# A change to a kernel

A Trainium2 kernel in Tile. Each change is traced through the code before it is run; then its result is given, and at the end why.

## The inputs

The reference program's inputs, by name, type and shape:

~~~text
x: float32 [4096, 512]
adj: int32 [4096, 4096]
L0_gnn_W: float32 [8, 512, 64]
L0_gnn_a: float32 [8, 128, 1]
L1_gnn_W1: float32 [8, 512, 64]
L1_gnn_a1: float32 [8, 128]
L1_gnn_Wo: float32 [512, 512]
L1_gnn_ao: float32 [1024]
L1_gnn_lin1_w: float32 [512, 1024]
L1_gnn_lin1_b: float32 [1024]
L1_gnn_lin2_w: float32 [1024, 512]
L1_gnn_lin2_b: float32 [512]
~~~

## The kernel

This version passes the check below. Parts that the changes do not touch are left out, as marked.

~~~python
import heapq
import math
from contextlib import ExitStack
import concourse.bass as bass
import concourse.tile as tile
from concourse import mybir
from concourse.bass import ts
from concourse.masks import make_identity
from concourse._compat import with_exitstack
F32 = mybir.dt.float32
BF16 = mybir.dt.bfloat16
I32 = mybir.dt.int32
# ... lines 13 to 15 left out
OP = mybir.AluOpType
# ... lines 17 to 19 left out
P = 128
N = 4096
F = 512
NT = N // P
NB = 512
NBLK = N // NB
NJ = NB // P
FC = F // P
G = 2
MG = 8
HID = 1024
HC = HID // P
# ... lines 32 to 35 left out
HS = 8
# ... lines 37 to 39 left out
GB = 7
KW = 512
FAR = -1e30
WIDE = 21
GT = 4
HW = N // 2
MORE = 4
# ... lines 47 to 49 left out
def tail(lam, k):
# ... lines 51 to 53 left out
    total = 0.0
# ... lines 55 to 58 left out
class Part:
    def __init__(self, t, lo, hi, last):
        self.t, self.lo, self.hi, self.last = t, lo, hi, last
# ... lines 62 to 65 left out
        self.more = MORE if self.folds else 0
        self.top = HW if self.folds else hi
        j = lo
        while j < self.top:
            lim = min(self.top, (j // 1024 + 1) * 1024)
            lam, k = 0.0, j
            while k < lim:
                more = lam + rate(top, k) + (rate(top, k + HW) if self.folds else 0.0)
# ... lines 74 to 93 left out
        self.off = self.n - self.chunks[1]
# ... lines 95 to 137 left out
):
    nc = tc.nc
    st0 = Stage("l0", 8, 64, dest_first=False)
    st1 = Stage("l1", 8, 64, dest_first=True)
    st2 = Stage("l2", 1, 512, dest_first=True)
    const = ctx.enter_context(tc.tile_pool(name="const", bufs=1))
# ... lines 144 to 165 left out
    def load_projection(pool, st, w, a):
        hs, dm = st.heads, st.dim
        w_sb = pool.tile([P, FC, hs, dm], F32, name=f"w_{st.name}")
        for c in range(FC):
            nc.sync.dma_start(w_sb[:, c], w[:, ts(c, P), :].rearrange("k f o -> f k o"))
        wa = pool.tile([P, FC, 2, hs], F32, name=f"wa_{st.name}")
        with tc.tile_pool(name=f"wload_{st.name}", bufs=2) as wp:
            for side in range(2):
                ab = wp.tile([P, hs, dm], F32, name="ab")
                nc.sync.dma_start(ab, a[:, ts(side, dm)].partition_broadcast(P))
                at = side if st.dest_first else 1 - side
                for c in range(FC):
                    prod = wp.tile([P, hs, dm], F32, name="prod")
                    nc.vector.tensor_mul(prod, w_sb[:, c], ab)
                    nc.vector.tensor_reduce(wa[:, c, at, :], prod, AX.X, OP.add)
        return w_sb, wa
# ... lines 182 to 202 left out
    def to_rows(sb, ps, cols, rows, hs):
        flat = cols.rearrange("p h t -> p (h t)")
        total = hs * NT
        for lo in range(0, total, P):
# ... lines 207 to 212 left out
    def row_shifts(st, first):
        hs = st.heads
        with tc.tile_pool(name=f"mx_{st.name}", bufs=1) as big, tc.tile_pool(
            name=f"mx2_{st.name}", bufs=2
        ) as sb, tc.tile_pool(name=f"mxp_{st.name}", bufs=2, space=PSUM) as ps:
# ... lines 218 to 265 left out
    def column_sums(pool, ps, st, hsb):
        w = st.heads * st.width
        cs = pool.tile([P, w], F32, name="cs")
        step = w if w <= 512 else w // 2
        for lo in range(0, w, step):
# ... lines 271 to 278 left out
        tiles = []
# ... lines 280 to 336 left out
    def heads_attention(st, first, nxt, proj_of, finish):
        hs, dm, w = st.heads, st.dim, st.width
        with ExitStack() as pools:
# ... lines 340 to 344 left out
            ps = pools.enter_context(tc.tile_pool(name=f"ps_{st.name}", bufs=1, space=PSUM))
            hsb = load_h(big, st)
            cs = column_sums(big, ps, st, hsb).rearrange("p (h w) -> p h w", h=hs)
            for b in range(NBLK):
# ... lines 349 to 368 left out
                for j in range(NJ):
                    nj = num[:, j]
                    none = sb.tile([P, hs], F32, name="none")
# ... lines 372 to 390 left out
        tiles = [o[:, j, :] for j in range(NJ)]
# ... lines 392 to 397 left out
    with tc.tile_pool(name="pre1", bufs=1) as big, tc.tile_pool(name="pre", bufs=3) as sb, \
            tc.tile_pool(name="prep", bufs=2, space=PSUM) as ps:
# ... lines 400 to 404 left out
    row_shifts(st0, first=True)
# ... lines 406 to 410 left out
    with tc.tile_pool(name="big_l2", bufs=1) as big, tc.tile_pool(name="sb_l2", bufs=2) as sb, \
            tc.tile_pool(name="wk_l2", bufs=2) as wk, \
            tc.tile_pool(name="acc_l2", bufs=1, space=PSUM) as pacc, \
            tc.tile_pool(name="ps_l2", bufs=1, space=PSUM) as ps:
# ... lines 415 to 434 left out
        cs = big.tile([P, FC], F32, name="cs")
        nc.vector.tensor_copy(cs, pcs)
        for b in range(NBLK):
            masks = load_mask(sb, None, b, False)
            acc = [pacc.tile([P, NB], F32, name=f"acc{c}") for c in range(FC)]
            total = sb.tile([P, G, NB], F32, name="total")
# ... lines 441 to 454 left out
            none = sb.tile([P, NB], F32, name="none")
# ... lines 456 to 508 left out
):
    nc = tc.nc
    pts = parts()
    for n, p in enumerate(pts):
        p.first = sum(q.n for q in pts[:n])
        p.at = sum(q.blocks for q in pts[:n])
    total = sum(p.n for p in pts)
    blocks_ = sum(p.blocks for p in pts)
    most = max(p.blocks for p in pts)
    longest = max(p.n for p in pts)
    kmax = max(p.k + p.more for p in pts)
    widest = max(sum(p.n for p in pts if p.t == t) for t in range(NT))
    const = ctx.enter_context(tc.tile_pool(name="sconst", bufs=1))
# ... lines 522 to 528 left out
    nc.vector.tensor_scalar(half_b, ident, 0.5, None, op0=OP.mult)
# ... lines 530 to 532 left out
    nc.gpsimd.memset(share, 1.0 / N)
# ... lines 534 to 536 left out
    nc.gpsimd.iota(iota_n, [[1, P]], base=0, channel_multiplier=0, allow_small_or_imprecise_dtypes=True)
# ... lines 538 to 541 left out
    idx = const.tile([P, total], I32, name="idx")
    nl = const.tile([P, total], F32, name="nl")
    hole = const.tile([P, total, 3], BF16, name="hole")
    nc.gpsimd.memset(hole, 0.0)
    s1 = const.tile([P, blocks_ * P], BF16, name="s1")
    class Stage2:
        def __init__(self, name, heads, dim, dest_first):
# ... lines 549 to 551 left out
            self.wide = HF + heads
            self.table = dram.tile([N + 1, self.row], F32, name=f"table_{name}")
# ... lines 554 to 556 left out
    st0 = Stage2("t0", 8, 64, dest_first=False)
    st1 = Stage2("t1", 8, 64, dest_first=True)
    st2 = Stage2("t2", 1, 512, dest_first=True)
    x1_d = dram.tile([N, F], F32, name="sx1_d")
    def load_projection(pool, sb, st, w, a):
        hs, dm = st.heads, st.dim
        st.w = pool.tile([P, FC, 2, st.wide], F32, name=f"sw_{st.name}")
        for c in range(FC):
            for j in range(2):
                mine = st.w[:, c, j, :HF]
                if hs > 1:
                    nc.sync.dma_start(
                        mine.rearrange("p (k o) -> p k o", o=dm),
                        w[ts(j, hs // 2), ts(c, P), :].rearrange("k f o -> f k o"),
                    )
                else:
                    nc.sync.dma_start(mine, w[0, ts(c, P), ts(j, HF)])
        def products(side, c, ab):
            prod = sb.tile([P, 2, HF], F32, name="sprod")
            nc.gpsimd.tensor_mul(
                prod, st.w[:, c, :, :HF], ab.rearrange("p h d -> p (h d)").rearrange("p (j f) -> p j f", j=2)
            )
            return lambda: sums(side, c, prod)
        def sums(side, c, prod):
            d = (side == 1) == st.dest_first
            if hs > 1:
                at = HF if d else HF + hs // 2
                nc.vector.tensor_reduce(
                    st.w[:, c, :, at : at + hs // 2],
                    prod.rearrange("p j (h d) -> p j h d", d=dm), AX.X, OP.add,
                )
            else:
                nc.vector.tensor_reduce(st.w[:, c, int(d), HF:], prod, AX.XY, OP.add)
        abs_ = []
        for side in range(2):
            ab = sb.tile([P, 8 * 64], F32, name="sab", bufs=2).rearrange("p (h d) -> p h d", d=dm)
            nc.sync.dma_start(ab, a[:, ts(side, dm)].partition_broadcast(P))
            abs_.append(ab)
        return [lambda side=side, c=c: products(side, c, abs_[side]) for c in range(FC) for side in range(2)]
    def turn_in(sb, ps, st, src, t):
        pt = ps.tile([P, FC, P], F32, name="pt", tag="ph")
        for c in range(FC):
            nc.tensor.transpose(pt[:, c, :], src[:, ts(c, P)], ident)
# ... lines 600 to 605 left out
    def project_half(ps, st, columns, j, n=P):
        ph = ps.tile([P, st.wide], F32, name="ph")
# ... lines 608 to 612 left out
    def part_out(st, hrow, ph, j, t, n=P):
        hs = st.heads
        part = HF + hs // 2 if hs > 1 else HF + j
        at = j * st.part if hs > 1 else 1 + j * HF
        nc.scalar.copy(hrow[:n, at : at + part], ph[:n, :part])
        if t < NT:
            m = hs // 2 if hs > 1 else 1 - j
            if m:
                nc.scalar.copy(st.s[:, t, j * m : (j + 1) * m], ph[:, st.wide - m :])
    def project_out(sb, st, halves, t, n=P):
# ... lines 623 to 632 left out
        if t < NT:
            for j, ph in enumerate(halves):
                m = hs // 2 if hs > 1 else 1 - j
                if m:
                    nc.scalar.copy(st.s[:, t, j * m : (j + 1) * m], ph[:, st.wide - m :])
    def split_s(sb, st, lo, n):
        shape = [P, n, 2, st.heads]
        s2 = sb.tile([P, 8, 2, HS], F32, name="s2")[:, :n, :, : st.heads]
        nc.vector.tensor_tensor(
# ... lines 642 to 644 left out
            op=OP.mult,
# ... lines 646 to 658 left out
    def mean_of_all_but(pool, ps, st, t):
        rest = pool.tile([P, 2, FC], F32, name="rest_mean")
        for i, (lo, hi) in enumerate(((0, t), (t + 1, NT))):
            if lo < hi:
                nc.vector.tensor_reduce(rest[:, i], st.xparts[:, :, lo:hi], AX.X, OP.add)
            else:
                nc.vector.memset(rest[:, i], 0.0)
        nc.vector.tensor_add(rest[:, 0], rest[:, 0], rest[:, 1])
        nc.vector.tensor_scalar_mul(rest[:, 0], rest[:, 0], 1.0 / N)
        halves = project_in(ps, st, lambda c: rest[:, 0, c : c + 1], 1)
# ... lines 669 to 673 left out
            at = j * st.part if st.heads > 1 else 1 + j * HF
            nc.scalar.copy(mrow[:, at : at + part], ph[:1, :part])
        return mrow
    def finish_mean(ps, st, mrow):
        lo = 0 if st.heads > 1 else 1
        mid = st.row // 2
        for a, b in ((lo, mid), (mid, st.row)):
            pm = ps.tile([P, st.wide], F32, name="ph")
            nc.tensor.matmul(pm[:1, : b - a], share, st.hrow[:, a:b], start=True, stop=True)
            nc.vector.tensor_add(mrow[:, a:b], mrow[:, a:b], pm[:1, : b - a])
        nc.sync.dma_start(st.table[N : N + 1, :], mrow)
    def edge_constants(big):
        frac = big.tile([P, KW], BF16, name="frac")
        nc.gpsimd.memset(frac, 0.0)
        nc.gpsimd.iota(frac[0:1, :], [[1, KW // 64], [0, 64]], base=0, channel_multiplier=0, allow_small_or_imprecise_dtypes=True)
# ... lines 689 to 708 stand in the diff
        own = big.tile([P, 2], F32, name="own_f")
        nc.gpsimd.iota(own, [[0, 2]], base=0, channel_multiplier=1, allow_small_or_imprecise_dtypes=True)
        nc.gpsimd.memset(own[:, 1:2], -1.0)
        own_b = big.tile([P, kmax + 2], BF16, name="own_b")
        nc.gpsimd.memset(own_b, 0.0)
        nc.gpsimd.tensor_copy(own_b[:, kmax:], own)
        before = big.tile([P, P], F32, name="before")
        nc.gpsimd.memset(before, 1.0)
        nc.gpsimd.affine_select(
            before, before, pattern=[[1, P]], compare_op=OP.is_gt, fill=0.0, base=0, channel_multiplier=-1
        )
        nc.gpsimd.memset(before[:HN, HN:], 0.0)
        after = big.tile([P, P], F32, name="after")
        nc.gpsimd.memset(after, -1.0)
        nc.gpsimd.affine_select(
            after, after, pattern=[[-1, P]], compare_op=OP.is_ge, fill=0.0, base=0, channel_multiplier=1
        )
        nc.gpsimd.tensor_copy(before[HN:, HN:], after[HN:, HN:])
        values = {}
        for i, (key, value) in enumerate((
            (8192.0, -8192.0), (2048.0, -2048.0), ("under", 2.0**-12 - 1.0), ("two", -2.0), ("half", -0.5),
        )):
            values[key] = big.tile([P, 1], F32, name=f"value{i}")
            nc.gpsimd.memset(values[key], value)
        def by_parts(name, of, rows=slice(0, P), rest=None):
            out_ = big.tile([P, len(pts)], F32, name=name)
            if rest is not None:
                nc.gpsimd.memset(out_, rest)
            v = 0
            while v < len(pts):
                e = v
                while e < len(pts) and of(pts[e]) == of(pts[v]):
                    e += 1
                nc.gpsimd.memset(out_[rows, v:e], float(of(pts[v])))
# ... lines 743 to 745 left out
        mids = by_parts("mids", lambda p: 1.0 - 2 * p.chunks[1] * P, others, 1.0)
        ends_at = by_parts("ends_at", lambda p: -p.n * P, others, 0.0)
        folded = next(v for v, p in enumerate(pts) if p.more)
        assert all(p.more == MORE for p in pts[folded:])
        nc.gpsimd.tensor_scalar(ends_at[:, folded:], ends_at[:, folded:], -MORE / 2, None, op0=OP.add)
        rooms = {
# ... lines 752 to 754 left out
        nc.gpsimd.memset(rooms["n"][HN:], 4.0 * N * longest)
        return frac, places, iota_e, iota_k, row1, own_b, before, values, mids, ends_at, rooms
    class Clock:
        def __init__(self):
            self.now, self.due, self.count, self.spare, self.idle = 0.0, [], 0, 0.0, []
        def later(self, delay, fn, *args):
            self.count += 1
            heapq.heappush(self.due, (self.now + delay, self.count, fn, args))
        def tick(self, cost):
            end = self.now + cost
            self.spare = min(self.spare + 1.2 * cost, 3.0)
            while True:
                if self.due and self.due[0][0] <= end:
                    at, _, fn, args = heapq.heappop(self.due)
                    self.now = max(self.now, at)
                    fn(*args)
                elif self.idle and self.spare > 0 and self.idle[0][0] <= end:
                    at, cost_, fn, args = self.idle.pop(0)
                    self.now = max(self.now, at)
                    self.spare -= cost_
                    fn(*args)
                else:
# ... lines 777 to 783 stand in the diff
        counts = big.tile([P, nv], F32, name="counts")
        middles = big.tile([P, nv], F32, name="middles")
# ... lines 786 to 791 stand in the diff
        while heavy or light:
            turns_ += heavy[:1] + light[:2]
            heavy, light = heavy[1:], light[2:]
        assert sorted(turns_) == list(range(nv))
        tiles = []
        for v in turns_:
            if pts[v].t not in tiles:
                tiles.append(pts[v].t)
        windows = []
        for v in turns_:
            p = pts[v]
            for w0_ in range(p.lo // 1024 * 1024, p.top, 1024):
                windows.append((v, w0_, max(w0_, p.lo), min(w0_ + 1024, p.top)))
        raws, sgs, keys = {}, {}, {}
        def load(t, h, pieces=1):
            raw = sb.tile([P, HW], I32, name="raw", bufs=4)
            w = HW // pieces
            for i in range(pieces):
                nc.sync.dma_start(raw[:, ts(i, w)], adj[ts(t, P), h * HW + i * w : h * HW + (i + 1) * w])
            raws[t, h] = raw
        def sign(t, h, pieces=1):
            raw = raws.pop((t, h))
            name, bufs = ("sg0", 1) if t == 0 else ("sg", 4)
            sg = sgs[t, h] = sb.tile([P, HW], BF16, name=name, bufs=bufs)
            w = HW // pieces
            for i in range(pieces):
                nc.scalar.activation(sg[:, ts(i, w)], raw[:, ts(i, w)], AF.Sign, bias=values["half"])
            if stream:
                load(*stream.pop(0))
        def fill(i):
# ... lines 822 to 825 left out
            for j in [a] + list(range((a // KW + 1) * KW, b, KW)):
                e, w = min(b, (j // KW + 1) * KW), j // KW
                out_ = key[:, j - w0_ : e - w0_]
                if pts[v].folds:
                    ways = [(half_b, sgs[pts[v].t, 0]), (ident_b, sgs[pts[v].t, 1])]
                    w += N // KW
                else:
                    ways = [(half_b, sgs[pts[v].t, j // HW])]
                for i_, (of, sg) in enumerate(ways):
                    nc.tensor.matmul(out_, of, sg[:, j % HW : j % HW + e - j], start=(i_ == 0), stop=False)
                nc.tensor.matmul(out_, places[:, w], frac[:, j % KW : j % KW + e - j], start=False, stop=True)
            clock.spare -= (1.29 if pts[v].folds else 0.86) * (b - a) / 1024
        def front(v, lst):
            p = pts[v]
            k, more = p.k, p.more
            wide = k + more
            qs = sb.tile([P, kmax + 1], F32, name="qs", bufs=3)[:, : wide + 1]
            off = ends_at[:, v : v + 1]
            signs = sb.tile([P, kmax], BF16, name="signs")[:, :wide]
            balance = sb.tile([P, 2], F32, name="balance")
            if more:
                nc.scalar.activation(lst[:, :more], lst[:, more : 2 * more], AF.Identity, bias=values["two"])
            nc.scalar.activation(signs, lst, AF.Sign, bias=values["under"], accum_out=balance[:, 0:1])
            if more:
                nc.scalar.activation(
                    signs[:, :more], lst[:, :more], AF.Sign, bias=values["under"], accum_out=balance[:, 1:2]
                )
            scale = 2048.0 if more else 8192.0
            nc.scalar.activation(qs[:, :wide], lst, AF.Identity, bias=values[scale], scale=scale)
            deg = sb.tile([P, 1], F32, name="deg")
            nc.gpsimd.tensor_scalar(deg, balance[:, 0:1], 0.5, wide / 2, op0=OP.mult, op1=OP.add)
            sum_ = deg
            if p.lo > 0:
                nc.gpsimd.tensor_add(degsum, degsum, deg)
# ... lines 860 to 867 stand in the diff
                nc.gpsimd.tensor_copy(counts[:, v : v + 1], deg)
            lim = sb.tile([P, 2], F32, name="lim", bufs=3)
            nc.gpsimd.tensor_sub(lim[:, 0:1], mids[:, v : v + 1], counts[:, v : v + 1])
            nc.gpsimd.tensor_mul(lim[:, 1:2], counts[:, v : v + 1], counts[:, v : v + 1])
            if more:
                off = sb.tile([P, 1], F32, name="off")
                nc.gpsimd.tensor_scalar(
                    off, balance[:, 1:2], -0.5, ends_at[:, v : v + 1], op0=OP.mult, op1=OP.add
                )
                both = sb.tile([P, 4], F32, name="both")[:, :more]
# ... lines 878 to 884 stand in the diff
            if more:
                nc.gpsimd.tensor_copy(over[:, 1:3, v], lst[:, more - 1 : more + k : k])
            else:
# ... lines 888 to 893 stand in the diff
            nc.tensor.matmul(prs, before, counts[:, v : v + 1], start=True, stop=True)
            clock.spare -= 0.3
            nc.scalar.activation(middles[:, v : v + 1], prs, AF.Identity, bias=lim[:, 0:1], scale=-2.0)
            nc.scalar.activation(qs[:, k:], prs, AF.Identity, bias=off, scale=-1.0)
            wide = p.blocks * P
# ... lines 899 to 905 stand in the diff
            shape = [P, 2, k + 1]
            nc.gpsimd.tensor_mul(q2, qs[:, None, :].to_broadcast(shape), half[:, :, None].to_broadcast(shape))
            nc.scalar.copy(rhs[:, :, : k + 1], q2)
# ... lines 909 to 917 stand in the diff
                using.append(1)
                back(*waiting.pop(0))
        def back(v, rhs, rest, lo, per):
            p = pts[v]
            k, c0, nch = p.k + p.more, p.first, p.n
            m = min(per, nch - lo)
            pl = ps.tile([P, m, k + 2], F32, name="pl")
            nc.tensor.matmul(
                pl, ident_b, own_b[:, None, kmax - k :].to_broadcast([P, m, k + 2]), start=True, stop=False
            )
            last = None
            for block, groups, chunks in blocks_in(p, lo, m):
                for of, w in ((rhs, k + 2), (rest, k + 1)):
                    if last:
                        nc.tensor.matmul(*last, start=False, stop=False)
                    clock.spare -= 0.11
                    last = pl[:, chunks, :w], s1[:, ts(p.at + block, P)], of[:, groups, :w]
# ... lines 935 to 946 stand in the diff
            p = pts[v]
# ... lines 948 to 954 stand in the diff
                nc.vector.tensor_tensor(
                    sel, iota_k[:, lo : lo + m, MORE - p.more : MORE + p.k], pl[:, :, k : k + 1].to_broadcast(shape), op=OP.is_equal
                )
                yield cost
                nc.vector.tensor_tensor(sel, sel, pl[:, :, :k], op=OP.mult)
                yield cost
                nc.vector.tensor_reduce(src, sel, AX.X, OP.add)
# ... lines 962 to 983 stand in the diff
            if cost is not None:
                side.append(one)
                clock.tick(cost)
        def maxima(v, cand):
            p, at, chains = pts[v], 0, []
            def chain(part, n_, r, at):
                for q in range(r):
                    nc.vector.max(out=cand[:, at + 8 * q : at + 8 * q + 8], in_=part)
                    yield 0.07 + n_ / 960
                    if q < r - 1:
                        left = sb.tile([P, 224], F32, name="left", bufs=3)[:, :n_]
                        nc.vector.match_replace(
                            out=left, in_to_replace=cand[:, at + 8 * q : at + 8 * q + 8], in_values=part, imm_value=-1.0
                        )
                        part = left
                        yield 0.13 + n_ / 960
            while done[0] < len(windows) and windows[done[0]][0] == v:
# ... lines 1001 to 1004 left out
                for j, n_, r in p.segs:
                    if a <= j < b:
                        todo.append(chain(key[:, j - w0_ : j - w0_ + n_], n_, r, at))
                        at += 8 * r
                while todo:
                    for one in todo[:2]:
                        cost = next(one, None)
                        if cost is None:
                            todo.remove(one)
                        else:
                            yield cost
# ... lines 1016 to 1019 left out
                while signed and signed[0][0] <= i + 2:
                    sign(*signed.pop(0)[1:])
        def rounds(n, v, cand):
            p = pts[v]
            k, more = p.k, p.more
            size = cand.shape[1]
            r8 = 8 * p.segs[0][2]
            skip = sum(n_ <= r8 for _, n_, _ in p.segs)
            last = cand.rearrange("p (s e) -> p s e", e=r8)[:, skip:, r8 - 1]
            nc.vector.tensor_reduce(over[:, 0, v : v + 1], last, AX.X, OP.max)
            yield 0.1
            lst_ = sb.tile([P, kmax], F32, name="lst", bufs=4)[:, : more + k]
            lst = lst_[:, more:]
            for q in range(k // 8):
                nc.vector.max(out=lst[:, ts(q, 8)], in_=cand)
                yield 0.07 + size / 960
                if q < k // 8 - 1:
                    nc.vector.match_replace(
                        out=cand, in_to_replace=lst[:, ts(q, 8)], in_values=cand, imm_value=-1.0
                    )
# ... lines 1040 to 1045 stand in the diff
        for g, (v, _, a, _) in enumerate(windows):
            for h in range(2) if pts[v].folds else [a // HW]:
                if (pts[v].t, h) not in [x[1:] for x in signed]:
                    signed.append((g + (pts[v].t == 0 and h == 1), pts[v].t, h))
        stream = [x[1:] for x in signed]
        t0_ = tiles[0]
        for t, h in [stream.pop(0) for _ in range(2)]:
            raws[t, h] = sb.tile([P, HW], I32, name="raw", bufs=4)
            sgs[t, h] = sb.tile([P, HW], BF16, name="sg", bufs=4)
        for i in range(HW // KW):
            for h in range(2):
                nc.sync.dma_start(
                    raws[t0_, h][:, ts(i, KW)], adj[ts(t0_, P), h * HW + i * KW : h * HW + (i + 1) * KW]
                )
        for i in range(HW // KW):
            for h in range(2):
                nc.scalar.activation(
# ... lines 1063 to 1071 stand in the diff
        fill(1)
        for n, v in enumerate(turns_):
            p = pts[v]
            size = sum(8 * r for _, _, r in p.segs)
            tag, bufs = ("cand0", 1) if p.t == 0 else ("candl", 1) if size > 128 else ("cand", 3)
            while len(lists) > 2 or any((pts[q].t == 0) == (p.t == 0) and sum(8 * r for _, _, r in pts[q].segs) > 128 for q in lists if size > 128):
                step()
            cand = sb.tile([P, size], F32, name="cand", bufs=bufs, tag=tag)
            for cost in maxima(v, cand):
                clock.tick(cost)
                if side:
                    step()
            lists.append(v)
            side.append(rounds(n, v, cand))
        while side or clock.due or clock.idle:
            if side:
                step()
# ... lines 1089 to 1094 stand in the diff
        nc.vector.tensor_scalar(over[:, 4], starts, 1.5, None, op0=OP.is_gt)
        worst = big.tile([P, 2], F32, name="worst")
        nc.vector.tensor_reduce(worst[:, 0:1], over, AX.XY, OP.max)
        nc.vector.tensor_scalar(worst[:, 0:1], worst[:, 0:1], 1.0, None, op0=OP.is_ge)
        pt = ps.tile([P, nv], F32, name="pt_n", tag="small")
        nc.tensor.matmul(pt[:1], ones, counts, start=True, stop=True)
        full = big.tile([1, nv], F32, name="full")
        nc.vector.tensor_tensor(full, pt[:1], rooms["all"][:1], op=OP.is_gt)
        nc.vector.memset(worst[:, 1:2], 0.0)
        nc.vector.tensor_reduce(worst[:1, 1:2], full, AX.X, OP.max)
        nc.vector.tensor_add(worst[:, 0:1], worst[:, 0:1], worst[:, 1:2])
        pf = ps.tile([P, 1], F32, name="prs", tag="small")
        nc.tensor.matmul(pf[:1], worst[:, 0:1], ones, start=True, stop=True)
        nc.vector.tensor_copy(flag, pf[:1])
    def blocks_in(p, lo, m):
        out = []
        for i in range(p.blocks):
            mine = [(g, c - lo) for g, c in enumerate((i, p.off + i)) if i < p.chunks[g] and lo <= c < lo + m]
            if len(mine) == 2:
                out.append((i, slice(0, 2), slice(mine[0][1], mine[1][1] + 1, p.off)))
            elif mine:
                g, c = mine[0]
                out.append((i, slice(g, g + 1), slice(c, c + 1)))
        return out
    class Unit:
        def __init__(self, t, runs, slots):
# ... lines 1121 to 1123 left out
            self.first = self.last = False
        def cut(self, m):
# ... lines 1126 to 1128 left out
            one.first, two.last = self.first, self.last
            return [one, two]
        def pick(self, a, base=0):
            at = 0
            for first, n in self.runs:
                yield slice(at, at + n), a[:, first - base : first - base + n]
                at += n
    def units_of(order):
        units = []
        for t in order:
            own = [
                Unit(t, [(p.first + i, n) for i, n in runs], slots)
                for p in pts if p.t == t for runs, *slots in p.units()
            ]
            own[0].first = own[-1].last = True
            units += own
        return units
    def parts_of(t):
        return [p for p in pts if p.t == t]
    most_slots = max(len(u.slots[0]) + len(u.slots[1]) for u in units_of(range(NT)))
    class Attention:
# ... lines 1150 to 1152 left out
        def gather(self, u):
            u.g = self.gp()
            for k, c in enumerate(u.chunks):
                nc.gpsimd.indirect_dma_start(
# ... lines 1157 to 1159 left out
                    in_offset=bass.IndirectOffsetOnAxis(ap=idx[:, c : c + 1], axis=0),
                    bounds_check=N,
                    oob_is_err=False,
                )
        def spread(self, t):
            st, hs = self.st, self.st.heads
            base, n = parts_of(t)[0].first, sum(p.n for p in parts_of(t))
            wide = n > WIDE
            for name, of in (("s", self.s), ("ls", self.ls)):
                of[t] = self.wk.tile(
                    [P, widest if wide else WIDE, hs], F32, name=f"{name}{hs}",
                    tag=f"{name}w" if wide else name, bufs=1 if wide else 3,
                )[:, :n]
            def scores(p, lo):
                pss = self.ps.tile([P, 20, 3, hs], F32, name="pss")
                m = min(20, p.n - lo)
                nc.tensor.matmul(
                    pss[:, :m], ident_b,
                    hole[:, p.first + lo : p.first + lo + m, :, None].to_broadcast([P, m, 3, hs]),
# ... lines 1179 to 1188 left out
                return p.first - base + lo, pss[:, :m]
# ... lines 1190 to 1196 left out
            last = scores(*cuts[-1])
            def rest():
                collect(*last)
                flat = self.s[t].rearrange("p m h -> p (m h)")
                nc.vector.scalar_tensor_tensor(
                    self.ls[t].rearrange("p m h -> p (m h)"), flat, ALPHA, flat, op0=OP.mult, op1=OP.max
                )
            return rest
        def weights(self, u):
            hs, base = self.st.heads, parts_of(u.t)[0].first
# ... lines 1207 to 1213 left out
            for at, s in u.pick(self.s[u.t], base):
                nc.vector.tensor_add(zd[:, at], by(s), d[:, at])
            nc.vector.scalar_tensor_tensor(z, z, ALPHA, z, op0=OP.mult, op1=OP.max)
            for at, ls in u.pick(self.ls[u.t], base):
# ... lines 1218 to 1225 left out
        def add(self, u):
            hs, n = self.st.heads, u.n
            if u.first:
                self.acc[u.t] = self.pacc.tile([P, 2, F], F32, name="acc")
                left = [sum(p.chunks[h] for p in pts if p.t == u.t) for h in range(2)]
                self.seen[u.t] = [0, 0], left
            sm = self.wk.tile([P, most_slots, HN], F32, name="sm")
            node = {k: nl[:, c : c + 1] for k, c in enumerate(u.chunks)}
            seen, left = self.seen[u.t]
            todo, at = [], 0
            for g, slots in enumerate(u.slots):
                of_g = iota_n[:, g * HN : (g + 1) * HN]
                if hs > 1 and slots:
                    k, n_ = slots[0], len(slots)
                    c = u.chunks[k]
                    assert u.chunks[k : k + n_] == list(range(c, c + n_))
                    shape = [P, n_, HN]
                    nc.vector.tensor_tensor(
                        sm[:, at : at + n_],
                        of_g[:, None, :].to_broadcast(shape),
                        nl[:, c : c + n_, None].to_broadcast(shape),
                        op=OP.is_equal,
                    )
                for i, k in enumerate(slots):
                    if hs == 1:
                        nc.vector.tensor_scalar(
                            sm[:, at + i], of_g, node[k], u.w[:, k], op0=OP.is_equal, op1=OP.mult
                        )
                    seen[g] += 1
                    todo.append((i, g, k, at + i, seen[g] == 1, seen[g] == left[g]))
# ... lines 1256 to 1286 left out
        def normal(self, sb, t):
            o = sb.tile([P, F], F32, name="o")
            acc, rd = self.acc.pop(t), self.den.pop(t)
            if self.st.heads > 1:
                shape = [P, 2, HS // 2, DM]
                nc.vector.tensor_tensor(
# ... lines 1293 to 1295 left out
                    op=OP.mult,
                )
            else:
                nc.vector.tensor_scalar(
                    o.rearrange("p (j f) -> p j f", j=2), acc[:, :, 1 : HF + 1], rd, None, op0=OP.mult
# ... lines 1301 to 1307 left out
    def layernorm(sb, y):
# ... lines 1309 to 1316 left out
        def rest():
            nc.vector.scalar_tensor_tensor(lg, mv[:, 1:2], EPS, r, op0=OP.add, op1=OP.mult)
            nc.vector.scalar_tensor_tensor(lg, lg, -0.5, r, op0=OP.mult, op1=OP.mult)
            nc.vector.scalar_tensor_tensor(r, lg, 1.5, r, op0=OP.add, op1=OP.mult)
            nc.vector.tensor_scalar(y, y, mv[:, 0:1], r, op0=OP.subtract, op1=OP.mult)
        return rest
    def heads_layer(gp, wk, sb, pp, st, nxt, fetch, finish, clear):
        many = [t for i in range(8) for t in (1 + i, NT // 2 - 1 - i)][: NT // 2 - 1]
        order = [t for pair in zip(range(NT - 1, NT // 2, -1), many) for t in pair] + [NT // 2, 0]
        assert sorted(order) == list(range(NT))
        units = units_of(order)
        units[-1:] = units[-1].cut(units[-1].n - 2)
        with tc.tile_pool(name=f"ha_{st.name}", bufs=2, space=PSUM, reuse_waits="tile") as pacc, \
                tc.tile_pool(name=f"hp_{st.name}", bufs=1, space=PSUM, reuse_waits="tile") as one, \
                tc.tile_pool(name=f"hq_{st.name}", bufs=2, space=PSUM, reuse_waits="tile") as ps, \
# ... lines 1332 to 1348 left out
            def norm(t, o, rest):
                rest()
# ... lines 1351 to 1354 left out
            def rows(t, halves):
# ... lines 1356 to 1358 left out
                return (split, lo) if out_.issuperset(range(lo, lo + 8)) else None
            def split(lo):
                split_s(pp, nxt, lo, 8)
            def run(of):
                for way in list(ways):
                    if way[0] is of:
                        ways.remove(way)
                        nxt_ = of(*way[1:])
                        if nxt_:
                            ways.append(nxt_)
            ways, out_ = [], set()
            for i, u in enumerate(units):
# ... lines 1371 to 1386 left out
                if u.first and pos > 0:
                    ways.append((divide, order[pos - 1]))
# ... lines 1389 to 1391 left out
            ways.append((divide, order[-1]))
            while ways:
# ... lines 1394 to 1398 left out
    late = layers.enter_context(tc.tile_pool(name="late", bufs=1, side="right"))
    with ExitStack() as pools:
        big = pools.enter_context(tc.tile_pool(name="eb", bufs=1))
        sb = pools.enter_context(tc.tile_pool(name="es", bufs=2))
        ps = pools.enter_context(tc.tile_pool(name="ep", bufs=1, space=PSUM))
# ... lines 1404 to 1406 left out
        constants = edge_constants(big)
        clock = Clock()
        xsum = big.tile([P, F], F32, name="xsum")
        def weigh(steps, gap, lag):
            for i, make in enumerate(steps):
                clock.later(i * gap, lambda make=make: clock.later(lag, make()))
        xrs = {}
        def ask0(t):
# ... lines 1415 to 1417 left out
        def turn0(t):
# ... lines 1419 to 1428 left out
            ask0(t + 2)
            clock.idle.append((clock.now + 2.0, 1.95, half0, (t, xt, 0)))
        def half0(t, xt, j):
            ph = project_half(pp, st0, lambda c: xt[:, c, :], j)
            clock.later(1.5, out0, t, ph, j)
            if j == 0:
                clock.idle.append((clock.now + 0.5, 1.95, half0, (t, xt, 1)))
        def out0(t, ph, j):
            if j == 0:
                clock.hrow = sb.tile([P, F + HS], F32, name="hrow")
            part_out(st0, clock.hrow, ph, j, t)
            if j == 0:
                return
            nc.sync.dma_start(st0.table[ts(t, P), :], clock.hrow)
            if t % 8 == 7:
                clock.later(0.5, split_s, sb, st0, t - 7, 8)
            if t == NT - 1:
                clock.later(2.0, project_mean, sb, pp, st0, xsum)
            else:
# ... lines 1448 to 1458 stand in the diff
            if n == 22:
                steps = load_projection(late, sb, st2, wo, ao)
                clock.later(20.0, weigh, steps, 4.0, 3.0)
        find_edges(big, sb, ps, pk, constants, clock, between)
    keep = ctx.enter_context(tc.tile_pool(name="lk", bufs=GT, reuse_waits="tile"))
    wk = ctx.enter_context(tc.tile_pool(name="lw", bufs=3, reuse_waits="tile"))
    sb = ctx.enter_context(tc.tile_pool(name="ls", bufs=2, reuse_waits="tile"))
    pp = layers.enter_context(tc.tile_pool(name="lp", bufs=2, side="right", reuse_waits="tile"))
    more = layers.enter_context(tc.tile_pool(name="lg", bufs=GB - GT, side="right", reuse_waits="tile"))
    turns = [0]
    def gp():
        turns[0] += 1
        return (keep if (turns[0] - 1) % GB < GT else more).tile([P, GC, F + HS], F32, name="g")
    def fetch0(t):
# ... lines 1473 to 1475 left out
    def finish0(o, t, xr):
        nc.vector.tensor_add(o, o, xr)
        norm = layernorm(sb, o)
        def rest():
            norm()
            nc.sync.dma_start(x1_d[ts(t, P), :], o)
        return rest
    heads_layer(gp, wk, sb, pp, st0, st1, fetch0, finish0, True)
    heads_layer(gp, wk, sb, pp, st1, st2, lambda t: None, lambda o, t, _: elu(sb, o), False)
    layers.close()
    with tc.tile_pool(name="tb", bufs=1, side="right", reuse_waits="tile") as big, \
            tc.tile_pool(name="ta", bufs=2, space=PSUM, reuse_waits="tile") as pacc, \
            tc.tile_pool(name="tp", bufs=1, space=PSUM, reuse_waits="tile") as ps, tc.manual_schedule():
# ... lines 1489 to 1491 left out
        blocks.insert(3, [NT - 9, 0, NT - 8, NT - 7])
        blocks.append([NT - 10, NT - 11])
        assert sorted(sum(blocks, [])) == list(range(NT))
# ... lines 1495 to 1497 left out
        at = Attention(st2, lambda: keep.tile([P, GC, F + HS], F32, name="g"), wk, pacc, ps)
# ... lines 1499 to 1513 left out
        def turn(t, o):
            b = next(b for b, block in enumerate(blocks) if t in block)
            j, nb = blocks[b].index(t), len(blocks[b])
            if j == 0:
                while any(r[1] == b - 2 and r[0] is first_dense for r in ready):
# ... lines 1519 to 1524 left out
            if j == nb - 1:
                per = HC // nb
                ready.extend((first_dense, b, range(i * per, (i + 1) * per)) for i in range(nb))
# ... lines 1528 to 1532 left out
        def close():
            while open_:
# ... lines 1535 to 1546 left out
        def second_dense(b, j):
# ... lines 1548 to 1556 left out
            def rest():
# ... lines 1558 to 1560 left out
            open_.append(rest)
# ... lines 1562 to 1566 left out
        for last, block in zip(blocks, blocks[1:]):
            chunks = sum(u.n for u in units if u.t in block)
            pace.update((t, 2 * len(last) / chunks) for t in block)
        due, folded = 0.0, None
        for i, u in enumerate(units):
# ... lines 1572 to 1593 left out
            while due >= 1 and ready:
# ... lines 1595 to 1600 left out
        while ready:
# ... lines 1602 to 1604 left out
def gat_stack_kernel(
# ... lines 1606 to 1610 left out
    *rest,
):
# ... lines 1613 to 1615 left out
    sparse_path(tc, flag, x, adj, *rest)
    full = nc.values_load(flag[0:1, 0:1], min_val=0, max_val=P, skip_runtime_bounds_check_because="a sum of 128 zeros and ones")
    with tc.If(full > 0):
        dense_path(tc, x, adj, adj_t, *rest)
def kernel(**inputs):
# ... lines 1621 to 1641 left out
    for name, a in host.items():
        a = np.ascontiguousarray(a)
        arrays[f"in_{name}_dram"] = a
        args.append(
            nc.dram_tensor(f"in_{name}_dram", a.shape, mybir.dt.from_np(a.dtype), kind="ExternalInput").ap()
        )
    args.append(nc.dram_tensor("out_0_dram", (N, F), F32, kind="ExternalOutput").ap())
# ... lines 1649 to 1652 left out
~~~

## The check

Each version is built for the chip and then run in the instruction-level simulator with its race detector on. The run must end, and the outputs must be finite and agree with the reference within bounds. A version can fail by a data race, a semaphore race, a deadlock, NaN or inf, wrong values, a read of memory that it has not written, or a refusal by the build. The simulator fills memory that was never written with NaN and refuses most reads of bytes that still belong to an earlier tile. Tile gives a tile its slot at its first write; tiles of one tag take their slots in the order in which the code first writes them, while other ready work may be reordered; a deadlock over slots is found when the kernel is built. The race detector takes semaphore waits and drains, with what follows from them, as order. Queue order serves between TensorE's matmuls and transposes, except in the row-tile case below; on another engine it does not order a compute instruction's write after an earlier compute instruction's read, whatever the distance. It also counts as data races, when nothing orders them, two engines on one PSUM bank and 32-partition quadrant, reads included; two matmuls from different row tiles of one tiling mode into one bank and quadrant; and two Pool instructions in which different Q7 cores both read or both write the same 16 partitions, the cores being counted from each operand's start partition. A wait on an engine's compute instruction covers its earlier compute instructions. Most reads of SBUF or PSUM bytes last written under another tensor's name are refused, padding included.

## Change 1, to the kernel above

~~~diff
--- before.py
+++ after.py
@@ -689,20 +689,26 @@
         nc.gpsimd.iota(frac[32:33, :], [[0, KW // 64], [1, 64]], base=0, channel_multiplier=0, allow_small_or_imprecise_dtypes=True)
         nc.gpsimd.memset(frac[64:65, :], 1.0)
         places = big.tile([P, (N + HW) // KW, P], BF16, name="places")
-        nc.gpsimd.memset(places, 0.0)
-        nc.gpsimd.memset(places[0:1, : N // KW], 64.0 / 8192)
-        nc.gpsimd.memset(places[32:33, : N // KW], 1.0 / 8192)
-        nc.gpsimd.memset(places[0:1, N // KW :], 64.0 / 2048)
-        nc.gpsimd.memset(places[32:33, N // KW :], 1.0 / 2048)
+        nc.vector.memset(places, 0.0)
+        nc.vector.memset(places[0:1, N // KW :], 64.0 / 2048)
+        nc.vector.memset(places[32:33, N // KW :], 1.0 / 2048)
+        for w in range(HW // KW):
+            nc.vector.memset(places[64:65, N // KW + w], 1.5 + w * KW / 2048)
+        nc.vector.memset(places[0:1, : N // KW], 64.0 / 8192)
+        nc.vector.memset(places[32:33, : N // KW], 1.0 / 8192)
         for w in range(N // KW):
-            nc.gpsimd.memset(places[64:65, w], 0.5 + w * KW / 8192)
-            if w < HW // KW:
-                nc.gpsimd.memset(places[64:65, N // KW + w], 1.5 + w * KW / 2048)
+            nc.vector.memset(places[64:65, w], 0.5 + w * KW / 8192)
         iota_e = big.tile([P, most * P], F32, name="iota_e")
         nc.gpsimd.iota(iota_e, [[1, most * P]], base=0, channel_multiplier=0, allow_small_or_imprecise_dtypes=True)
-        iota_k = big.tile([P, longest, MORE + kmax], F32, name="iota_k")
+        wide_k = max(p.k for p in pts if p.more)
+        iota_k = big.tile([P, longest, MORE + wide_k], F32, name="iota_k")
         nc.gpsimd.iota(iota_k[:, :, :MORE], [[-P, longest], [-1, MORE]], base=-1, channel_multiplier=0, allow_small_or_imprecise_dtypes=True)
-        nc.gpsimd.iota(iota_k[:, :, MORE:], [[-P, longest], [1, kmax]], base=0, channel_multiplier=0, allow_small_or_imprecise_dtypes=True)
+        nc.gpsimd.iota(iota_k[:, :, MORE:], [[-P, longest], [1, wide_k]], base=0, channel_multiplier=0, allow_small_or_imprecise_dtypes=True)
+        iota_0 = big.tile([P, kmax], F32, name="iota_0")
+        nc.gpsimd.iota(iota_0, [[1, kmax]], base=0, channel_multiplier=0, allow_small_or_imprecise_dtypes=True)
+        ahead = big.tile([P, longest], F32, name="ahead")
+        nc.gpsimd.iota(ahead, [[P, longest]], base=0, channel_multiplier=0, allow_small_or_imprecise_dtypes=True)
+        iota_k = iota_k, iota_0, ahead
         row1 = big.tile([P, 2], F32, name="row1")
         nc.gpsimd.iota(row1, [[0, 2]], base=1, channel_multiplier=1, allow_small_or_imprecise_dtypes=True)
         nc.gpsimd.tensor_mul(row1, row1, half)
@@ -777,7 +783,7 @@
                     break
             self.now = end
     def find_edges(big, sb, ps, pk, constants, clock, between):
-        frac, places, iota_e, iota_k, row1, own_b, before, values, mids, ends_at, rooms = constants
+        frac, places, iota_e, (iota_k, iota_0, ahead), row1, own_b, before, values, mids, ends_at, rooms = constants
         nv = len(pts)
         over = big.tile([P, 5, nv], F32, name="over")
         nc.vector.memset(over, 0.0)
@@ -786,6 +792,8 @@
         starts = big.tile([P, nv], F32, name="starts")
         ends = big.tile([P, nv], F32, name="ends")
         degsum = big.tile([P, 1], F32, name="degsum")
+        srcs = big.tile([P, total], F32, name="srcs")
+        found, settled = set(), [0, total]
         heavy = [v for v, p in enumerate(pts) if p.t < 8]
         light = [v for v, p in reversed(list(enumerate(pts))) if p.t >= 8]
         turns_ = [light.pop(0)]
@@ -860,8 +868,10 @@
                 sum_ = degsum
             elif not p.last:
                 nc.gpsimd.tensor_copy(degsum, deg)
-            if p.last:
-                none = sb.tile([P, 1], F32, name="none")
+            none = sb.tile([P, 1], F32, name="none")
+            if p.lo == 0 and p.last:
+                nc.gpsimd.tensor_scalar(counts[:, v : v + 1], deg, 1.0, None, op0=OP.max)
+            elif p.last:
                 nc.gpsimd.tensor_scalar(none, sum_, 0.5, None, op0=OP.is_lt)
                 nc.gpsimd.tensor_add(counts[:, v : v + 1], deg, none)
             else:
@@ -878,7 +888,7 @@
                 nc.gpsimd.tensor_scalar(both, lst[:, :more], 1.0, 2048.0, op0=OP.is_ge, op1=OP.mult)
                 nc.gpsimd.tensor_sub(qs[:, more : 2 * more], qs[:, more : 2 * more], both)
             if p.last:
-                nc.gpsimd.tensor_scalar(none, none, float(N), None, op0=OP.mult)
+                nc.gpsimd.tensor_scalar(none, sum_, 0.5, float(N), op0=OP.is_lt, op1=OP.mult)
                 nc.gpsimd.tensor_scalar(
                     qs[:, more : more + 1], qs[:, more : more + 1], 0.0, none, op0=OP.max, op1=OP.add
                 )
@@ -888,6 +898,9 @@
                 nc.gpsimd.tensor_copy(over[:, 1, v : v + 1], lst[:, k - 1 : k])
             clock.later(2.2, middle, v, qs, lim, off)
         def middle(v, qs, lim, off):
+            if comparing:
+                return clock.later(0.3, middle, v, qs, lim, off)
+            comparing.append(v)
             p = pts[v]
             k = p.k + p.more
             prs = ps.tile([P, 1], F32, name="prs", tag="small")
@@ -899,7 +912,6 @@
             here = s1[:, p.at * P : p.at * P + wide]
             far = sb.tile([P, most * P], F32, name="far", bufs=1)[:, :wide]
             nc.scalar.activation(far, iota_e[:, :wide], AF.Square, bias=middles[:, v : v + 1], scale=2.0)
-            nc.gpsimd.tensor_scalar(here, far, lim[:, 1:2], None, op0=OP.is_lt)
             rhs = sb.tile([P, 2 * (kmax + 2)], BF16, name="rhs", bufs=3)[:, : 2 * (k + 2)].rearrange("p (h w) -> p h w", h=2)
             rest = sb.tile([P, 2 * (kmax + 1)], BF16, name="rest", bufs=3)[:, : 2 * (k + 1)].rearrange("p (h w) -> p h w", h=2)
             q2 = sb.tile([P, 2 * (kmax + 1)], F32, name="q2")[:, : 2 * (k + 1)].rearrange("p (h w) -> p h w", h=2)
@@ -909,9 +921,14 @@
             nc.gpsimd.tensor_copy(rhs[:, :, k + 1], row1)
             nc.gpsimd.tensor_sub(rest, q2, rhs[:, :, : k + 1])
             per = 512 // (k + 2)
-            for lo in range(0, p.n, per):
-                clock.later(2.0 + 3.5e-3 * wide, queue, v, rhs, rest, lo, per)
-        waiting, using = [], []
+            def compare():
+                nc.vector.tensor_scalar(here, far, lim[:, 1:2], None, op0=OP.is_lt)
+                comparing.remove(v)
+                for lo in range(0, p.n, per):
+                    clock.later(0.5 + 1e-3 * wide, queue, v, rhs, rest, lo, per)
+                yield 0.07 + wide / 960
+            clock.later(1.0 + 1e-3 * wide, side.insert, 0, compare())
+        waiting, using, side, comparing = [], [], [], []
         def queue(*what):
             waiting.append(what)
             if not using:
@@ -935,12 +952,32 @@
             nc.tensor.matmul(*last, start=False, stop=True)
             cs = slice(c0 + lo, c0 + lo + m)
             nc.scalar.copy(nl[:, cs], pl[:, :, k + 1])
-            nc.gpsimd.tensor_scalar(hole[:, cs, 0], nl[:, cs], -0.5, FAR, op0=OP.is_lt, op1=OP.mult)
             kk = None
-            if k >= 100:
+            if not p.more:
                 kk = sb.tile([P, longest], F32, name="kk")[:, :m]
                 nc.scalar.copy(kk, pl[:, :, k])
+                nc.gpsimd.tensor_add(kk, kk, ahead[:, lo : lo + m])
             clock.later(1.6, pick, v, lo, per, pl, kk)
+        def settle(lo, hi):
+            if lo == hi:
+                return
+            assert found.issuperset(range(lo, hi))
+            past = sb.tile([P, (total + 1) // 2], F32, name="past", bufs=1)[:, : hi - lo]
+            nc.gpsimd.tensor_scalar(hole[:, lo:hi, 0], nl[:, lo:hi], -0.5, FAR, op0=OP.is_lt, op1=OP.mult)
+            nc.gpsimd.tensor_scalar(past, nl[:, lo:hi], -0.5, 2.0 * N, op0=OP.is_lt, op1=OP.mult)
+            nc.gpsimd.tensor_add(past, past, srcs[:, lo:hi])
+            nc.gpsimd.tensor_copy(idx[:, lo:hi], past)
+        def settle_all():
+            lo = settled[0]
+            while lo < settled[1] and lo in found:
+                lo += 1
+            hi = settled[1]
+            while hi > lo and hi - 1 in found:
+                hi -= 1
+            for a, b in ((settled[0], lo), (hi, settled[1])):
+                for c in range(a, b, total // 2):
+                    settle(c, min(c + total // 2, b))
+            settled[:] = [lo, hi]
         def pick(v, lo, per, pl, kk):
             side.insert(0, picks(v, lo, per, pl, kk))
         def picks(v, lo, per, pl, kk):
@@ -948,7 +985,7 @@
             k, c0, nch = p.k + p.more, p.first, p.n
             m = min(per, nch - lo)
             cs = slice(c0 + lo, c0 + lo + m)
-            src = sb.tile([P, longest], F32, name="src")[:, :m]
+            src = srcs[:, cs]
             sel = sb.tile([P, 512], F32, name="sel", bufs=1)[:, : m * k].rearrange("p (m k) -> p m k", k=k)
             if kk is None:
                 shape, cost = [P, m, k], 0.07 + m * k / 960
@@ -962,22 +999,19 @@
             else:
                 for c in range(m):
                     nc.vector.scalar_tensor_tensor(
-                        sel[:, c], iota_k[:, lo + c, MORE : MORE + k], kk[:, c : c + 1], pl[:, c, :k],
+                        sel[:, c], iota_0[:, :k], kk[:, c : c + 1], pl[:, c, :k],
                         op0=OP.is_equal, op1=OP.mult, accum_out=src[:, c : c + 1],
                     )
                     cost = 0.3
                     if c < m - 1:
                         yield cost
-            past = sb.tile([P, longest], F32, name="past")[:, :m]
-            nc.gpsimd.tensor_scalar(past, nl[:, cs], -0.5, 2.0 * N, op0=OP.is_lt, op1=OP.mult)
-            nc.gpsimd.tensor_add(past, past, src)
-            nc.gpsimd.tensor_copy(idx[:, cs], past)
+            found.update(range(cs.start, cs.stop))
             if waiting:
                 clock.later(0.4, back, *waiting.pop(0))
             else:
                 using.pop()
             yield cost
-        side, lists = [], []
+        lists = []
         def step():
             one = side.pop(0)
             cost = next(one, None)
@@ -1040,6 +1074,8 @@
                     yield 0.13 + size / 960
             front(v, lst_)
             between(n)
+            if n in (nv - 12, nv - 4):
+                settle_all()
             lists.remove(v)
         done = [0]
         signed = []
@@ -1063,9 +1099,9 @@
                     sgs[t0_, h][:, ts(i, KW)], raws[t0_, h][:, ts(i, KW)], AF.Sign, bias=values["half"]
                 )
         del signed[:2]
-        between(-1)
         for _ in range(2):
             load(*stream.pop(0))
+        between(-1)
         while signed[0][0] <= 3:
             sign(*signed.pop(0)[1:])
         fill(0)
@@ -1089,6 +1125,8 @@
             else:
                 clock.spare = 1.0
                 clock.tick(0.5)
+        settle_all()
+        assert settled[0] == settled[1]
         nc.vector.tensor_add(starts, counts, middles)
         nc.vector.tensor_sub(ends, counts, middles)
         nc.vector.tensor_tensor(over[:, 3], ends, rooms["n"], op=OP.is_gt)
@@ -1448,11 +1486,10 @@
                 clock.idle.append((clock.now, 0.95, turn0, (t + 1,)))
         def between(n):
             if n < 0:
-                weigh(load_projection(big, sb, st0, w0, a0), 1.4, 2.8)
-            if n == 0:
-                clock.later(9.0, ask0, 0)
-                clock.later(9.0, ask0, 1)
-                clock.idle.append((clock.now + 12.0, 0.95, turn0, (0,)))
+                clock.later(5.0, weigh, load_projection(big, sb, st0, w0, a0), 1.4, 2.8)
+                clock.later(12.0, ask0, 0)
+                clock.later(12.0, ask0, 1)
+                clock.idle.append((clock.now + 18.0, 0.95, turn0, (0,)))
             if n == 14:
                 steps = load_projection(late, sb, st1, w1, a1)
                 clock.later(20.0, weigh, steps, 4.0, 3.0)
~~~

### Trace

1. Hunks in order.
 - `places` memsets move from Pool to Vector and are reordered.
 - `iota_k` shrinks to `wide_k`; new constants `iota_0` and `ahead` are packed with it in a tuple.
 - `find_edges` unpacks that tuple.
 - New `srcs` [P, total], `found` and `settled`.
 - `front`: `counts` and `none` are recomputed.
 - `middle`: a `comparing` gate; the compare into `here` becomes a Vector generator in `side`.
 - `back`: `hole` is no longer written there; `kk` is made for every part without `more`, plus `ahead`.
 - `settle` and `settle_all` write `hole` and `idx` in bulk.
 - `picks` writes `srcs`.
 - `between(-1)` moves after two loads, and its timings change.

2. `places`. Are all rows written, and in the right order? The full zero memset comes first. Row 0 and row 32 then get columns `8:` and `:8`, and row 64 gets `8+w` for w=0..3 and `w` for w=0..7. With KW=512, the row-64 folded values are 1.5, 1.75, 2.0, 2.25, and the others run from 0.5 to 0.9375, the same values as before. Start partitions are 0, 32 and 64. The overlapping writes share one engine and one tile, and Tile tracks write-after-write. Moving them off Pool also removes Pool pairs. Closed.

3. `iota_k` width. Who reads past `MORE + wide_k`? The only printed read in the broadcast branch is `MORE - p.more : MORE + p.k`, taken when `kk is None`, which now means `p.more` is nonzero. There `p.k <= wide_k`. The other branch reads `iota_0[:, :k]` with k ≤ kmax. Both fit. The returned tuple still has eleven entries, and the nested unpack matches.

4. Does the new `kk` select the same element? Before: `iota_k[lo+c, MORE+i] = i - 128*(lo+c)` compared with `kk`. Now `kk + 128*(lo+c)` is compared with i. The values are integers far below 2^24, so fp32 is exact. For lo=0, c=0 the addend is 0; for c=3 it is 384; the last chunk reads `ahead[p.n-1]`, and p.n ≤ `longest`. Scalar writes `kk`, Pool adds in place in SBUF, Vector reads it as a pointer scalar. Pool never touches `pl`, which is PSUM. `sel` holds m*k ≤ 512 columns, since per = 512 // (k+2). Closed.

5. `counts`. For `p.lo == 0 and p.last` the sum is `deg`, and max(deg, 1) equals deg + (deg < 0.5) for whole deg ≥ 0. For a later last part, `none` is written, read into `counts`, then rewritten as (sum < 0.5)*4096. For the first kind the only write is that second one, before its read as a pointer scalar. For a part that is not last, `none` is never written and never read, so it takes no slot. `degsum` is not altered between the two reads.

6. `far` has one buffer, and its read now comes from a generator run later. Can a second `middle` write `far` before the first compare is traced? `if comparing: return clock.later(0.3, ...)` stops it; `comparing.remove(v)` runs after the Vector instruction is traced. The retry always advances the time by 0.3, so `tick` ends. The generator enters at `side` position 0 and the next `step()` runs it. The closing loop runs until `side`, `due` and `idle` are empty. No livelock.

7. Does any matmul read `s1` before the compare? `queue` is scheduled only inside `compare()`, after `tensor_scalar(here, far, ...)`. So write precedes read in trace order, and Tile adds the wait. Operands are legal: fp32 SBUF in, bf16 SBUF out, a [P,1] fp32 pointer.

8. Tiles held longer: `lim` and `qs` with 3 buffers, `off` with the pool's 2, `rhs` and `rest` with 3. Can another front write `off` before an older `middle` reads it? After a front the middle comes at 2.2; a blocked one waits for one compare, about 1.0 + 1e-3*wide plus a step. With 1000 columns that is about 2 more. A folded part has windows up to 2048, so one `max` pass over them alone costs 2048/960 = 2.1, with repeats for r > 1 and interleaved `rounds`. `lists` is held to three. Three folded fronts inside about 4 units would need clustered endings, and the part sizes sit in left-out lines. No cycle can be shown.

9. `rhs` is held until its last `back`. `picks` for any part with k < 100 without `more` would now take m steps rather than three. At k=50, per is 9, so nine steps at 0.3 interleaved with maxima. Against a later part's maxima of several units this would lengthen the queue. It is a possible slot pressure, but k and n per part are not printed. Left as risk.

10. `srcs`, `idx` and `hole`. Does `settle` read unwritten columns? `found.update(range(cs.start, cs.stop))` follows the last write of the slice, and `assert found.issuperset(range(lo, hi))` guards each bulk read. First call at n = nv-12: lo climbs from 0 through found columns, hi falls from total, and both outer ranges are settled in pieces of total//2, which fit `past`. Final call: every pick is finished, lo reaches the old hi, so `settled` closes and the assert holds. `nl` for those columns was copied in `back` before its pick. `hole` planes 1 and 2 keep their initial memset. The readers of `idx` and `hole` come after `find_edges`. Complete.

11. Timing of the projection. `weigh` runs at 5.0; products start at 5 + 1.4*i, i=0..7, the last at 14.8; its sum comes at 17.6. `turn0` is idle from 18.0 and `half0` from 20.0, with due events taken first. So `st.w` columns from `HF` are written before `project_half` reads them. `ask0(0)` and `ask0(1)` at 12 precede `turn0`. The `sprod` tie (product 2 and sum 0, both at 7.8) is the same tie as 2.8 and 2.8 before: the same order is traced at both origins.

12. Space: `srcs` adds 4*total bytes, `past` 2*total, `iota_0` and `ahead` little; `iota_k` loses 4*longest*(kmax - wide_k), and the small `src` and `past` tiles go. The total cannot be formed from the printed lines, and the pieces partly offset.

13. Weighing: numerics, indices and reads close. The riskiest new access is the delayed Vector read of `far`, closed by `if comparing`. What remains is slot pressure on `lim`, `rhs`, `off` or SBUF space, possible but unshown. The forecast is that the version passes.

Verdict before the run: it passes the check (chance of passing: 72 in 100).

### Result

The version passed the check. It also gave the right result on a Trainium2 chip.

## Why change 1 passed

A near version deadlocked:

~~~text
DeadlockException: Deadlock detected!
Tile far_2866 (needed by I-2867, InstActivation from kernel.py::911) is waiting for a slot of tag 'far' (without tag= or offset=, a tile's tag is its name) of pool 'es' (bufs=1); all of that tag's slots are held by far_2841.
Tile pl_2920 (needed by I-2921, InstMatmult from kernel.py::938) is waiting for a slot of tag 'pl' (without tag= or offset=, a tile's tag is its name) of pool 'ep' (bufs=1); all of that tag's slots are held by pl_2881.
If the tiles on a line above must be live at the same time, raise bufs= for their tag or give some of them another tag.
  line 1682, in kernel: with tile.TileContext(nc) as tc:
~~~

From that version to this one:

~~~diff
--- before.py
+++ after.py
@@ -899,4 +899,7 @@
             clock.later(2.2, middle, v, qs, lim, off)
         def middle(v, qs, lim, off):
+            if comparing:
+                return clock.later(0.3, middle, v, qs, lim, off)
+            comparing.append(v)
             p = pts[v]
             k = p.k + p.more
@@ -921,9 +924,10 @@
             def compare():
                 nc.vector.tensor_scalar(here, far, lim[:, 1:2], None, op0=OP.is_lt)
+                comparing.remove(v)
                 for lo in range(0, p.n, per):
                     clock.later(0.5 + 1e-3 * wide, queue, v, rhs, rest, lo, per)
                 yield 0.07 + wide / 960
             clock.later(1.0 + 1e-3 * wide, side.insert, 0, compare())
-        waiting, using, side = [], [], []
+        waiting, using, side, comparing = [], [], [], []
         def queue(*what):
             waiting.append(what)
~~~

`far` has `bufs=1`, and its only printed reader, the compare, now runs from a generator inserted into `side` at least 1.0 after `middle` writes the tile. The risk is that a second `middle` traces its Square activation into `far` before the first compare is traced. `if comparing: return clock.later(0.3, ...)` forbids this, because `comparing.remove(v)` stands after the Vector `tensor_scalar` that reads `far`.

The near version lacks exactly these lines. Its message says that far_2866, needed by an InstActivation, waits for far_2841, and that pl_2920 waits for pl_2881. Likely the second Square sat on the Scalar queue ahead of the `nl` and `kk` copies that read pl_2881, while the compare that frees far_2841 had been traced later, on Vector behind picks that need pl_2920. The message names the slots, not this whole chain.

The deciding rule, from the message and from Tile's build-time deadlock check, is that the last reader of a one-slot tile must not stand behind, or depend on, in-order work that depends on a later tile of that tag. Before the change, the Pool compare followed the Square directly inside `middle`. The near version's deadlock was found at build, so it gave no program. The version with the gate passed the check and also ran correctly on the chip.

The trace in hindsight. Step 6 decided it: it asked about a second write of `far` before the first compare and closed it with the gate. Its clause that the next `step()` runs the generator is too strong, since `pick` also inserts at position 0 and one that falls due later in the same tick goes ahead of it; the gate holds all the same. Step 7 correctly placed `queue` after the compare.

Step 8 is false in "A folded part has windows up to 2048": windows are cut by `min(w0_ + 1024, p.top)`, so none exceeds 1024, and only the part's whole span can reach 2048. The 2.1 is the cost of two full windows.

Steps 8, 9 and 12 rested partly on unprinted part sizes. The pass settles that `off`, `rhs` and `rest` cause no build deadlock and that the space fits, for this build.

To carry over. When the only reader of a single-buffered tile is moved from right after its write into a deferred generator on another engine, check that nothing can trace the next write of that tag before that reader is traced.
